# Output-projection waits, the residual add and one weight split around the last self-attention turn

A Trainium2 kernel in raw Bass, reviewed for correctness before it was run.

## The reference

~~~python
import numpy as np
import jax
import jax.numpy as jnp
def _softmax(x, axis=-1):
    return jax.nn.softmax(x, axis=axis)
def _gelu(x):
    return jax.nn.gelu(x, approximate=True)
def _silu(x):
    return jax.nn.silu(x)
def _sigmoid(x):
    return jax.nn.sigmoid(x)
def _layernorm(x, axis=-1, eps=1e-05):
    m = jnp.mean(x, axis=axis, keepdims=True)
    v = jnp.var(x, axis=axis, keepdims=True)
    return (x - m) / jnp.sqrt(v + eps)
def _scatter_add(tgt, idx, src, axis=0):
    return tgt.at[idx].add(src)
def _segment_sum(src, seg, n):
    return jax.ops.segment_sum(src, seg, n)
kernel_name = 'mk_decoder_postln_d1_seqx_r4_9bbc1a'
def setup_inputs(seed: int=0):
    np.random.seed(seed)
    _w = jnp.asarray
    def _rec_inputs():
        import jax
        import jax.numpy as jnp
        _rk = jax.random.key(seed)
        x = 7.22e-05 + 1 * jax.random.normal(jax.random.fold_in(_rk, 1), (8, 256, 512), jnp.float32)
        _lenS = 256 - jax.random.randint(jax.random.fold_in(_rk, 7), (8,), 0, max(1, 256 // 4) + 1, jnp.int32)
        _lenS2 = 256 - jax.random.randint(jax.random.fold_in(_rk, 8), (8,), 0, max(1, 256 // 4) + 1, jnp.int32)
        _ctx_512P = jax.random.normal(jax.random.fold_in(_rk, 11), (8, 16, 128), jnp.float32)
        _ctx_512c = jax.random.dirichlet(jax.random.fold_in(_rk, 511), 0.3 * jnp.ones((16,), jnp.float32), (8, 256))
        _ctx_512t = jnp.einsum('bsk,bkd->bsd', _ctx_512c, _ctx_512P)
        _ctx_512t = _ctx_512t * jax.lax.rsqrt(jnp.mean(jnp.square(_ctx_512t)) + 1e-12) * 0.953939
        ctx_512 = -0.000514642 + 1.00011 * (_ctx_512t + 0.3 * jax.random.normal(jax.random.fold_in(_rk, 611), (8, 256, 128), jnp.float32))
        return (x, ctx_512)
    x, ctx_512 = _rec_inputs()
    def _L0_attn_setup():
        import math
        import jax, jax.numpy as jnp
        import numpy as np
        N_EMBD = 512
        N_HEAD = 16
        N_KV_HEAD = 4
        HEAD_DIM = N_EMBD // N_HEAD
        GROUP = N_HEAD // N_KV_HEAD
        key = jax.random.key(seed)
        ks = jax.random.split(key, 6)
        B, T = (2, 512)
        s = 1.0 / math.sqrt(N_EMBD)
        x = jax.random.normal(ks[0], (B, T, N_EMBD), dtype=jnp.float32)
        Wq = jax.random.normal(ks[1], (N_EMBD, N_HEAD * HEAD_DIM), dtype=jnp.float32) * s
        Wk = jax.random.normal(ks[2], (N_EMBD, N_KV_HEAD * HEAD_DIM), dtype=jnp.float32) * s
        Wv = jax.random.normal(ks[3], (N_EMBD, N_KV_HEAD * HEAD_DIM), dtype=jnp.float32) * s
        Wo = jax.random.normal(ks[4], (N_EMBD, N_EMBD), dtype=jnp.float32) * s
        return {'x': x, 'Wq': Wq, 'Wk': Wk, 'Wv': Wv, 'Wo': Wo}
    _L0_attn_all = _L0_attn_setup()
    _L0_attn_in = {k: v for k, v in _L0_attn_all.items() if k in ('Wq', 'Wk', 'Wv', 'Wo')}
    del _L0_attn_all
    def _L0_xattn_setup():
        import jax, jax.numpy as jnp
        import numpy as np
        B, S, H, NH, L = (2, 512, 512, 16, 128)
        HD = H // NH
        key = jax.random.key(seed)
        k1, k2, k3, k4, k5 = jax.random.split(key, 5)
        scale = 0.02
        return {'q': jax.random.normal(k1, (B, S, H), dtype=jnp.float32), 'latent_kv': jax.random.normal(k2, (B, S, L), dtype=jnp.float32), 'Wq': jax.random.normal(k3, (H, H), dtype=jnp.float32) * scale, 'Wkv_expand': jax.random.normal(k4, (2 * H, L), dtype=jnp.float32) * scale, 'Wout': jax.random.normal(k5, (H, H), dtype=jnp.float32) * scale}
    _L0_xattn_all = _L0_xattn_setup()
    _L0_xattn_in = {k: v for k, v in _L0_xattn_all.items() if k in ('Wq', 'Wkv_expand', 'Wout')}
    del _L0_xattn_all
    def _L0_ffn_setup():
        import jax, jax.numpy as jnp
        import numpy as np
        import math
        B, S, D = (2, 512, 512)
        P = 4
        PW = 2
        L = 2
        STD = 0.02
        EPS = 1e-05
        def _layer_norm(x, g, b):
            m = jnp.mean(x, axis=-1, keepdims=True)
            v = jnp.mean(jnp.square(x - m), axis=-1, keepdims=True)
            return (x - m) * jax.lax.rsqrt(v + EPS) * g + b
        key = jax.random.key(seed)
        ks = jax.random.split(key, 16)
        n = lambda k, shape: jax.random.normal(k, shape, dtype=jnp.float32) * STD
        inp = {'x': jax.random.normal(ks[0], (B, S, D), dtype=jnp.float32), 'amp_w': n(ks[1], (D, D)), 'amp_b': jnp.zeros((D,), jnp.float32), 'ph_w': n(ks[2], (D, D)), 'ph_b': jnp.zeros((D,), jnp.float32), 'ent_w': n(ks[3], (L, D, P * D)), 'ent_b': jnp.zeros((L, P * D), jnp.float32), 'ent_pw': n(ks[4], (L, P * D, D)), 'ent_pb': jnp.zeros((L, D), jnp.float32), 'path_w': n(ks[5], (L, PW, D, D)), 'path_b': jnp.zeros((L, PW, D), jnp.float32), 'phase': jax.random.normal(ks[6], (L, PW, D), dtype=jnp.float32), 'ln3_g': jnp.ones((L, D), jnp.float32), 'ln3_b': jnp.zeros((L, D), jnp.float32), 'ln4_g': jnp.ones((L, D), jnp.float32), 'ln4_b': jnp.zeros((L, D), jnp.float32)}
        return inp
    _L0_ffn_all = _L0_ffn_setup()
    _L0_ffn_in = {k: v for k, v in _L0_ffn_all.items() if k in ('amp_w', 'amp_b', 'ph_w', 'ph_b', 'ent_w', 'ent_b', 'ent_pw', 'ent_pb', 'path_w', 'path_b', 'phase', 'ln3_g', 'ln3_b', 'ln4_g', 'ln4_b')}
    del _L0_ffn_all
    return {'x': x, 'ctx_512': ctx_512, 'L0_attn_Wq': _L0_attn_in['Wq'], 'L0_attn_Wk': _L0_attn_in['Wk'], 'L0_attn_Wv': _L0_attn_in['Wv'], 'L0_attn_Wo': _L0_attn_in['Wo'], 'L0_xattn_Wq': _L0_xattn_in['Wq'], 'L0_xattn_Wkv_expand': _L0_xattn_in['Wkv_expand'], 'L0_xattn_Wout': _L0_xattn_in['Wout'], 'L0_ffn_amp_w': _L0_ffn_in['amp_w'], 'L0_ffn_amp_b': _L0_ffn_in['amp_b'], 'L0_ffn_ph_w': _L0_ffn_in['ph_w'], 'L0_ffn_ph_b': _L0_ffn_in['ph_b'], 'L0_ffn_ent_w': _L0_ffn_in['ent_w'], 'L0_ffn_ent_b': _L0_ffn_in['ent_b'], 'L0_ffn_ent_pw': _L0_ffn_in['ent_pw'], 'L0_ffn_ent_pb': _L0_ffn_in['ent_pb'], 'L0_ffn_path_w': _L0_ffn_in['path_w'], 'L0_ffn_path_b': _L0_ffn_in['path_b'], 'L0_ffn_phase': _L0_ffn_in['phase'], 'L0_ffn_ln3_g': _L0_ffn_in['ln3_g'], 'L0_ffn_ln3_b': _L0_ffn_in['ln3_b'], 'L0_ffn_ln4_g': _L0_ffn_in['ln4_g'], 'L0_ffn_ln4_b': _L0_ffn_in['ln4_b']}
def reference(x, ctx_512, L0_attn_Wq, L0_attn_Wk, L0_attn_Wv, L0_attn_Wo, L0_xattn_Wq, L0_xattn_Wkv_expand, L0_xattn_Wout, L0_ffn_amp_w, L0_ffn_amp_b, L0_ffn_ph_w, L0_ffn_ph_b, L0_ffn_ent_w, L0_ffn_ent_b, L0_ffn_ent_pw, L0_ffn_ent_pb, L0_ffn_path_w, L0_ffn_path_b, L0_ffn_phase, L0_ffn_ln3_g, L0_ffn_ln3_b, L0_ffn_ln4_g, L0_ffn_ln4_b):
    import jax
    import jax.numpy as jnp
    def _L0_attn_ref(x, Wq, Wk, Wv, Wo):
        import math
        import jax, jax.numpy as jnp
        import numpy as np
        N_EMBD = 512
        N_HEAD = 16
        N_KV_HEAD = 4
        HEAD_DIM = N_EMBD // N_HEAD
        GROUP = N_HEAD // N_KV_HEAD
        B, T, _ = x.shape
        q = (x @ Wq).reshape(B, T, N_HEAD, HEAD_DIM).transpose(0, 2, 1, 3)
        k = (x @ Wk).reshape(B, T, N_KV_HEAD, HEAD_DIM).transpose(0, 2, 1, 3)
        v = (x @ Wv).reshape(B, T, N_KV_HEAD, HEAD_DIM).transpose(0, 2, 1, 3)
        k = jnp.repeat(k, GROUP, axis=1)
        v = jnp.repeat(v, GROUP, axis=1)
        scale = 1.0 / math.sqrt(HEAD_DIM)
        att = jnp.einsum('bhqd,bhkd->bhqk', q, k) * scale
        causal = jnp.tril(jnp.ones((T, T), dtype=bool))
        att = jnp.where(causal[None, None], att, -jnp.inf)
        att = jax.nn.softmax(att, axis=-1)
        y = jnp.einsum('bhqk,bhkd->bhqd', att, v)
        y = y.transpose(0, 2, 1, 3).reshape(B, T, N_EMBD)
        return y @ Wo
    def _L0_xattn_ref(q, latent_kv, Wq, Wkv_expand, Wout):
        import jax, jax.numpy as jnp
        import numpy as np
        B, S, H, NH, L = (2, 512, 512, 16, 128)
        HD = H // NH
        b, sq, _ = q.shape
        sk = latent_kv.shape[1]
        qp = q @ Wq.T
        kv = latent_kv @ Wkv_expand.T
        k, v = jnp.split(kv, 2, axis=-1)
        qh = qp.reshape(b, sq, NH, HD).transpose(0, 2, 1, 3)
        kh = k.reshape(b, sk, NH, HD).transpose(0, 2, 1, 3)
        vh = v.reshape(b, sk, NH, HD).transpose(0, 2, 1, 3)
        inv_sqrt_d = 1.0 / jnp.sqrt(jnp.float32(HD))
        scores = jnp.einsum('bhqd,bhkd->bhqk', qh, kh) * inv_sqrt_d
        causal = jnp.tril(jnp.ones((sq, sk), dtype=bool))
        scores = jnp.where(causal, scores, jnp.finfo(scores.dtype).min)
        attn = jax.nn.softmax(scores, axis=-1)
        out = jnp.einsum('bhqk,bhkd->bhqd', attn, vh)
        out = out.transpose(0, 2, 1, 3).reshape(b, sq, H)
        return out @ Wout.T
    def _L0_ffn_ref(x, amp_w, amp_b, ph_w, ph_b, ent_w, ent_b, ent_pw, ent_pb, path_w, path_b, phase, ln3_g, ln3_b, ln4_g, ln4_b):
        import jax, jax.numpy as jnp
        import numpy as np
        import math
        B, S, D = (2, 512, 512)
        P = 4
        PW = 2
        L = 2
        STD = 0.02
        EPS = 1e-05
        def _layer_norm(x, g, b):
            m = jnp.mean(x, axis=-1, keepdims=True)
            v = jnp.mean(jnp.square(x - m), axis=-1, keepdims=True)
            return (x - m) * jax.lax.rsqrt(v + EPS) * g + b
        amp = jax.nn.sigmoid(x @ amp_w + amp_b)
        ph = jnp.tanh(x @ ph_w + ph_b) * math.pi
        h = (jnp.cos(ph) + jnp.sin(ph)) * amp
        for l in range(L):
            e = h @ ent_w[l] + ent_b[l]
            ent = e @ ent_pw[l] + ent_pb[l]
            h = _layer_norm(h + ent, ln3_g[l], ln3_b[l])
            t = jnp.einsum('bsd,pdf->pbsf', h, path_w[l]) + path_b[l][:, None, None, :]
            mod = jnp.cos(phase[l]) + jnp.sin(phase[l])
            interf = jnp.sum(t * mod[:, None, None, :], axis=0)
            h = _layer_norm(h + interf, ln4_g[l], ln4_b[l])
        return h
    x = _layernorm(x + _L0_attn_ref(x, L0_attn_Wq, L0_attn_Wk, L0_attn_Wv, L0_attn_Wo), axis=-1)
    x = _layernorm(x + _L0_xattn_ref(x, ctx_512, L0_xattn_Wq, L0_xattn_Wkv_expand, L0_xattn_Wout), axis=-1)
    x = _layernorm(x + _L0_ffn_ref(x, L0_ffn_amp_w, L0_ffn_amp_b, L0_ffn_ph_w, L0_ffn_ph_b, L0_ffn_ent_w, L0_ffn_ent_b, L0_ffn_ent_pw, L0_ffn_ent_pb, L0_ffn_path_w, L0_ffn_path_b, L0_ffn_phase, L0_ffn_ln3_g, L0_ffn_ln3_b, L0_ffn_ln4_g, L0_ffn_ln4_b), axis=-1)
    return x
_drawn_inputs = setup_inputs
def setup_inputs(seed=0):
    import zlib
    import numpy as np
    out = dict(_drawn_inputs(seed))
    spreads = {'L0_ffn_amp_b': (0.0, 0.1),
     'L0_ffn_ph_b': (0.0, 0.1),
     'L0_ffn_ent_b': (0.0, 0.1),
     'L0_ffn_ent_pb': (0.0, 0.1),
     'L0_ffn_path_b': (0.0, 0.1),
     'L0_ffn_ln3_g': (1.0, 0.2),
     'L0_ffn_ln3_b': (0.0, 0.1),
     'L0_ffn_ln4_g': (1.0, 0.2),
     'L0_ffn_ln4_b': (0.0, 0.1)}
    factors = {'L0_xattn_Wq': 21.679}
    for name, (base, spread) in spreads.items():
        noise = np.random.default_rng([zlib.crc32(name.encode()), seed]).standard_normal(out[name].shape)
        drawn = base * np.exp(spread * noise) if base else spread * noise
        out[name] = jnp.asarray(drawn.astype(out[name].dtype))
    for name, factor in factors.items():
        out[name] = (out[name] * factor).astype(out[name].dtype)
    return out
~~~

## The kernel before

This version passed the check below.

Parts that the change does not touch are left out, as marked.

~~~python
from contextlib import ExitStack
import concourse.bass as bass
from concourse import mybir
F32 = mybir.dt.float32
F32R = mybir.dt.float32r
BF16 = mybir.dt.bfloat16
ALU = mybir.AluOpType
ACT = mybir.ActivationFunctionType
AX = mybir.AxisListType
P = 128
B, S, D = 8, 256, 512
L = 128
NH, HD = 16, 32
NKV = 4
KT = D // P
TT = S // P
HG = P // HD
NG = NH // HG
EW = 4 * D
ET = EW // P
NL, NP = 2, 2
BT = 4
NB = B * S // (BT * P)
EPS = 1e-5
SCALE = HD ** -0.5
MASKED = -1e30
SQRT_HALF = 0.5 ** 0.5
PI = 3.141592653589793
N_COLS = 2 * KT + 2 * (2 * NL - 1) * KT + NL * KT
MOD_LINKS = 12
KV = NKV * HD
OFF_K = 0
OFF_V = OFF_K + KT * KV
OFF_Q = OFF_V + KT * KV
OFF_WO = OFF_Q + KT * D
W_ATT = OFF_WO + KT * D
OFF_CKV, OFF_CQ, OFF_COUT = 0, OFF_Q, OFF_WO
OFF_AMP, OFF_PH = 0, KT * D
OFF_ENT = [0, 2 * KT * D]
OFF_PATH = [KT * D, 3 * KT * D]
W_FFN = 4 * KT * D
# ... lines 42 to 71 left out
class Banks:
# ... lines 73 to 80 left out
    def wait_drained(self, name):
        self.eng.wait_ge(self.plan.drained[self.plan.bank(name)], self.plan.value(self.it, name))
    def filled(self, name, ins):
        ins.then_inc(self.plan.full[self.plan.bank(name)], 1)
    def drain(self, name, ins):
        ins.then_inc(self.plan.drained[self.plan.bank(name)], 1)
def wait_alone(eng, sem, value, s_passed):
    eng.wait_ge(sem, value)
    eng.sem_inc(s_passed, 1)
def split_products(t, out, lhs, rhs, kts, first=True, last=True):
    for n, k in enumerate(kts):
        for m, (a, b) in enumerate(((0, 0), (0, 1), (1, 0))):
# ... lines 93 to 95 left out
def build(nc, A):
    with ExitStack() as whole:
        def sem(name):
            return whole.enter_context(nc.semaphore(name))
        def sb(ctx, name, shape, dt=F32):
            return ctx.enter_context(nc.sbuf_tensor(name, shape, dt))
        banks = [whole.enter_context(nc.psum_tensor(f"bank{i}", [P, 512], F32)) for i in range(8)]
# ... lines 103 to 134 left out
class Turn:
    def __init__(self, before, own, after, base, r=None, stride=0, last=False):
        self.last = last
        self.before, self.own, self.after = before, own, after
        self.base, self.r, self.stride = base, r, stride
        self.par = base % 2
        self.unit, self.units = 0, 0
    def lin(self, per, off=0):
        const = per * self.base + off
        return const if self.r is None else self.r * (per * self.stride) + const
    def groups(self, first, per=1, off=0):
        return self.lin(per * NG, per * (first + 1) + off)
    def steps(self):
# ... lines 148 to 225 left out
NO_PRODUCT = ("sp", "gs")
GATES = ("ph", "amp")
UNITS_OF_STEP = 3
PROLOGUE = [("sk", 0)] + [("sq", i) for i in range(NG)]
SINE_BEHIND = ("sk", 0)
SPLIT = ("sk", "sq", "ck", "cq", "x1t", "xt")
STACKED = ("sk", "sq", "ck", "cq")
P_BANKS = (3, 4)
T_BANKS, O_BANK = (5, 6), 7
S_BANKS = (0, 1, 2)
R_BANKS = P_BANKS + T_BANKS + (O_BANK,) + S_BANKS
class Products:
# ... lines 238 to 266 left out
    def value(self, t, name):
        bank, n = t.at[name]
        return n if t.r is None else t.r * t.per[bank] + n
    def tile(self, t, name, banks):
        return banks[R_BANKS[t.at[name][0]]]
    def wait_free(self, eng, t, name):
# ... lines 273 to 288 left out
    def wait_drained(self, eng, t, name):
        eng.wait_ge(self.drained[t.at[name][0]], self.value(t, name))
    def filled(self, t, name, ins):
        ins.then_inc(self.full[t.at[name][0]], 1)
    def drain(self, t, name, ins):
        ins.then_inc(self.drained[t.at[name][0]], 1)
LOADS = 3 * 16
def attention_phase(nc, ctx, sb, sem, A, banks, zone, zone_raw, acc, ident, s_const, s_passed, ffn):
# ... lines 297 to 299 left out
    K3 = 3 * HD
    q3 = sb(ctx, "q3", [P, NG, HG, S], F32R)
    k3 = sb(ctx, "k3", [P, NG // 2, HG, 2, S], F32R)
    oT = sb(ctx, "oT", [P, 2, 2, NG, S], F32R)
    stage = sb(ctx, "stage", [P, HG, 2, S], F32R)
    kstage = sb(ctx, "kstage", [P, 2, 2 * S], F32R)
    x1b = sb(ctx, "x1b", [P, TT, D])
    RR = 3
    raw = sb(ctx, "raw", [P, RR, 2, D])
    PW = S // 2 + S
    UNITS = "ABC"
# ... lines 311 to 318 left out
    def W(h, first, n):
        tile, off = next((tile, off) for tile, off in ((w_o, OFF_WO), (w_q, OFF_Q), (w_kv, 0)) if first >= off)
        return tile[:, h, first - off:first - off + n]
    GR = 2 * RR
    gate_raw = raw[:, :, :, :].rearrange("p k z d -> p (k z) d")
# ... lines 324 to 326 left out
    WQ = 16
    WROWS = KT * P // WQ
# ... lines 329 to 362 left out
    s_O, s_rT, s_o = sem("s_O"), sem("s_rT"), sem("s_o")
    s_oh, s_os = sem("s_oh"), sem("s_os")
    s_bn, s_agg = sem("s_bn"), sem("s_agg")
    s_var, s_rstd, s_norm = sem("s_var"), sem("s_rstd"), sem("s_norm")
# ... lines 367 to 372 left out
    selfs = [Turn("self", "self", "self", 1), Turn("self", "self", "self", 2)]
    last_self = Turn("self", "self", "cross", B - 1)
    first_cross = Turn("self", "cross", "cross", B)
    crosses = [Turn("cross", "cross", "cross", n, last=n == 2 * B - 2) for n in range(B + 1, 2 * B - 1)]
    last_cross = Turn("cross", "cross", None, 2 * B - 1)
    flush = Turn("cross", None, None, 2 * B)
    ROUNDS = (B - 2) // 2
    unit_at, unit_turn = 0, {}
    for ts in ([first], selfs, [last_self], [first_cross], *([t] for t in crosses), [last_cross], [flush]):
        for t in ts:
            if len(ts) == 2:
# ... lines 384 to 391 left out
    def every_turn(eng, body):
        body(first)
        with eng.Fori(0, ROUNDS) as r:
            for t in selfs:
                t.r = r
                body(t)
        body(last_self)
        body(first_cross)
        for t in crosses:
# ... lines 401 to 403 left out
    U = len(UNITS)
# ... lines 405 to 413 left out
    PARKED = 2 + KT
    PARKING = [2 * 4 * D + 2 * D, 2 * 4 * D + 3 * D] + [KT * KV + n * D for n in range(KT)]
    PARKED_FREE = 2
# ... lines 417 to 419 left out
        if n < PARKED:
            return zone_raw[:, PARKING[n]:PARKING[n] + D], s_wring[n], 16
        return x1b[:, n % 2, :], s_wring[PARKED + n % 2], 16 * ((n - PARKED) // 2 + 1)
    def gate_piece(g):
        return (g + OFF_PH // D) % (2 * KT)
    def piece_of(n):
        name, k, _ = CROSS_PIECES[n]
        return A[name][:, k * D:(k + 1) * D] if name == "w_ckv" else A[name][k * P:(k + 1) * P, :]
    s_whi, s_wlo, s_plo = sem("s_whi"), sem("s_wlo"), sem("s_plo")
    def by_columns(tile, i):
        return tile.rearrange("p (k n) -> p k n", k=KT)[:, :, i * P:(i + 1) * P]
    def by_rows(n, off):
        return [(s_wraw[n], [W(h, off + c, D) for h in range(2)], w_raw[n][:, c:c + D]) for c in range(0, w_raw[n].shape[1], D)]
    def raw_query(i):
        return w_raw["w_q"][:, i * D:(i + 1) * D]
    SELF_PIECES = by_rows("w_k", OFF_K) + [(s_wq[i], [by_columns(w_q[:, h, :], i) for h in range(2)], raw_query(i).rearrange("p (k n) -> p k n", k=KT)) for i in range(KT)] + \
                  by_rows("w_v", OFF_V) + by_rows("w_o", OFF_WO)
    CROSS_PIECES = [("w_ckv", 0, OFF_CKV)] + [("w_cq", c, OFF_CQ + c * D) for c in range(KT)] + [("w_ckv", 1, OFF_CKV + D)] + \
                   [("w_cout", c, OFF_COUT + c * D) for c in range(KT)]
    KEYS, QUERIES, VALUES, OUTPUTS = 1, 1 + KT, 2 + KT, 2 + 2 * KT
    C_KEYS, C_QUERIES, C_VALUES, C_OUTPUTS = OUTPUTS + 1, OUTPUTS + 1 + KT, OUTPUTS + 2 + KT, OUTPUTS + 2 + 2 * KT
    BY_GPSIMD = range(C_KEYS, C_QUERIES)
    LAST_OUTPUTS = range(OUTPUTS - 2, OUTPUTS)
    def split_at(t, i, early):
        if t is first and i >= 2 and not early:
            return VALUES + 2 * (i - 2), VALUES + 2 * (i - 1)
        if t is last_self:
            return {(0, False): (OUTPUTS, C_KEYS + 2), (1, False): (C_KEYS + 2, C_QUERIES), (2, True): (C_QUERIES, C_VALUES)}.get((i, early), (0, 0))
        if t is first_cross and i >= 2 and not early:
            return C_VALUES + 2 * (i - 2), C_VALUES + 2 * (i - 1)
        return 0, 0
    if True:
        def sync(q):
            xT_of = A["xT"].rearrange("(k p) (b s) -> b p k s", p=P, b=B)
            ctx_of = A["ctxT"].rearrange("p (b s) -> b p s", b=B)
            x_of, x1_of, x2_of = (A[n].rearrange("b (t p) d -> b p t d", p=P) for n in ("x", "x1", "x2"))
            def load_weights(n):
                k = w_raw[n].shape[1] // A[n].shape[1]
                q.dma_start(w_raw[n].rearrange("p (k n) -> p k n", k=k), A[n].rearrange("(k p) n -> p k n", p=P)).then_inc(s_wraw[n], 16)
            def load_piece(n):
                if n >= PARKED + 2:
                    wait_alone(q, s_wlo, OUTPUTS + n - 2 + 1, s_passed)
                home, s_home, _ = piece_home(n)
                q.dma_start(home, piece_of(n)).then_inc(s_home, 16)
            def load_row(row):
                if row >= RR:
                    wait_alone(q, s_flo, row - RR + 1, s_passed)
                    wait_alone(q, s_fb, row - RR + 1, s_passed)
                l, kt = divmod(row, ET)
                for z, n in enumerate(("ent_wT", "ent_pw")):
                    q.dma_start(raw[:, row % RR, z, :], A[n][l, kt * P:(kt + 1) * P, :]).then_inc(s_fraw[row % RR], 16)
            def load_gate(g):
                if g < GR:
                    wait_alone(q, s_flo, NL * ET, s_passed)
                    wait_alone(q, s_fb, NL * ET, s_passed)
# ... lines 475 to 485 left out
            def path_index(t):
                return t.par, (t.base // 2 if t.r is None else t.r + t.base // 2)
            def load_path(t):
                wait_alone(q, s_pst, t.lin(16), s_passed)
# ... lines 490 to 511 left out
            def stack_q(t, name, n):
# ... lines 513 to 515 left out
                if n.base > 0:
                    wait_alone(q, s_S, n.lin(U * NG, U * (i + 1 - NG)), s_passed)
                for row, part in enumerate((0, 1, 0)):
                    q.dma_start(q3[row:K3:3, i, :, :].bitcast(F32), stage[:, i, part, :].bitcast(F32)).then_inc(s_qst[i], 16)
            def stack_k(t, name, n):
# ... lines 521 to 523 left out
                if kind == "sk" and n.base > 1:
                    wait_alone(q, s_S, n.lin(U * NG, -U * NG), s_passed)
                if kind == "ck":
                    wait_alone(q, s_S, n.lin(U * NG, U * (2 * i + 2 - NG)), s_passed)
                for row, part in enumerate((0, 0, 1)):
                    rows = slice(row, K3, 3)
                    if kind == "sk":
                        q.dma_start(k3[rows, n.par, :, 1, :].bitcast(F32), kstage[:, part, 0:S].bitcast(F32)).then_inc(s_kst, 16)
                    else:
                        q.dma_start(k3[rows, i, :, :, :].rearrange("p j g s -> p j (g s)").bitcast(F32), kstage[:, part, :].bitcast(F32)).then_inc(s_kst, 16)
# ... lines 534 to 547 left out
            def body(t):
                if t in (first_cross, crosses[0]):
                    if t is first_cross:
                        pr.wait_full(q, last_self, ("x1t", TT - 1))
                        q.sem_inc(s_passed, 1)
                    else:
# ... lines 554 to 558 left out
                def between(i):
# ... lines 560 to 585 left out
                    if i == 1 and t.own == "self" and t.after == "self" and t is not first:
                        load_path(t)
                    if t is last_self and i == 0:
                        load_path(t)
                    if t is last_self and i == 1:
                        wait_alone(q, s_xs, B, s_passed)
                        for row in range(RR - 1):
# ... lines 593 to 622 left out
                    if t is flush and i == 1:
                        wait_alone(q, s_O, t.lin(NG), s_passed)
                        ffn.load_stage(q, 2)
                        ffn.load_path_bias(q)
# ... lines 627 to 647 left out
        def gpsimd(g):
# ... lines 649 to 666 left out
            HALF = D // 2
# ... lines 668 to 765 left out
            M = 1.5 * 2 ** 23
# ... lines 767 to 783 left out
        def scalar(s):
# ... lines 785 to 794 left out
            def hi(t, name, out, scale=1.0):
                pr.wait_full(s, t, name)
                src = pr.tile(t, name, banks)[:, 0:512 if len(out.shape) == 3 else out.shape[1]]
# ... lines 798 to 800 left out
            def values(t, name, out):
                pr.wait_full(s, t, name)
                pr.drain(t, name, s.activation(out, pr.tile(t, name, banks)[:, 0:out.shape[1]], ACT.Copy))
# ... lines 804 to 831 left out
            def row_hi(row):
                if row == 0:
                    s.wait_ge(s_wlo, OUTPUTS + PARKED)
                if row == 3:
                    s.wait_ge(s_pc, B)
# ... lines 837 to 841 left out
            def gate(m):
# ... lines 843 to 846 left out
                pr.drain(t_ph, ("ph", m), ffn.phase(s, m, pr.tile(t_ph, ("ph", m), banks)))
# ... lines 848 to 850 left out
                pr.drain(t_amp, ("amp", m), ffn.amplitude(s, m, pr.tile(t_amp, ("amp", m), banks)))
                ffn.h0_hi(s, m, m + 1)
            xT_of = A["xT"].rearrange("(k p) (b s) -> b p k s", p=P, b=B)
            H = KT // 2
# ... lines 855 to 871 left out
            def body(t):
# ... lines 873 to 879 left out
                def step(i):
                    def exponentials(u):
                        if t.turned(i):
                            s.wait_ge(s_T, t.groups(i - 2, U, u + 1))
                        s.wait_ge(s_max, t.groups(i - 1, U, u + 1))
                        heads = range(HG) if u == 0 else range(2 * (u - 1), 2 * u)
                        width, qt = (P, 0) if u == 0 else (S, 1)
# ... lines 887 to 890 left out
                    def copy(u):
                        s.wait_ge(s_T, t.groups(i - 2, U, u + 1))
                        bank = banks[T_BANKS[(U * (i - 1) + u) % 2]]
                        if u == 0:
                            if t.closed(i):
                                s.wait_ge(s_O, t.groups(i - 2))
                            out, src = probT[:, :, 0:P], bank[:, :].rearrange("p (j q) -> p j q", j=HG)
                        else:
# ... lines 899 to 905 left out
                for i in range(t.steps()):
                    step(i)
                    weights(*split_at(t, i, True))
                    for name in t.fillers(i):
                        if name[0] not in GATES:
                            projection(t, name)
                    if t is first_cross and i == 2:
                        pr.wait_full(s, t, ("wo", TT - 1))
                    weights(*split_at(t, i, False))
                    if t is last_cross and i == NG - 1:
                        s.preload_act_table_set("silu_and_others")
                    if t is flush and i == 0:
# ... lines 918 to 930 left out
        def vector(v):
            def weights(first, last):
                for n in range(first, last):
                    if n < OUTPUTS:
                        _, (hi, to), src = SELF_PIECES[n]
                    else:
                        (hi, to), src = (W(h, CROSS_PIECES[n - OUTPUTS][2], D) for h in range(2)), piece_home(n - OUTPUTS)[0]
                    if n in BY_GPSIMD or n in LAST_OUTPUTS:
                        continue
                    v.wait_ge(s_whi, n + 1)
                    done = 1
                    if n == OUTPUTS:
                        v.wait_ge(s_plo, len(LAST_OUTPUTS))
                        done += len(LAST_OUTPUTS)
                    if n - 1 == BY_GPSIMD[-1]:
                        v.wait_ge(s_plo, len(LAST_OUTPUTS) + len(BY_GPSIMD))
                        done += len(BY_GPSIMD)
                    v.tensor_tensor(to, src, hi.bitcast(F32), ALU.subtract).then_inc(s_wlo, done)
            def lo(t, name, hi, out, scale=1.0):
                pr.wait_hi(v, t, name)
                src = pr.tile(t, name, banks)[:, 0:512 if len(out.shape) == 3 else out.shape[1]]
# ... lines 952 to 954 left out
            def projection(t, name):
# ... lines 956 to 962 left out
                elif kind == "x1t":
                    x1T = xT[:, 1 - t.par, :, :, i * P:(i + 1) * P]
                    lo(t, name, x1T[:, 0, :, :], x1T[:, 1, :, :])
                elif kind == "xt":
# ... lines 967 to 972 left out
                elif kind == "sv":
                    pr.wait_full(v, t, name)
                    pr.drain(t, name, v.tensor_copy(vT, pr.tile(t, name, banks)[:, 0:S]))
                    pr.wait_drained(v, t, name)
                    v.sem_inc(s_vT, 1)
                elif kind == "vt":
                    pr.wait_full(v, t, name)
                    pr.drain(t, name, v.tensor_copy(sv[:, t.par, :, :], pr.tile(t, name, banks)[:, 0:S].rearrange("p (t k) -> p t k", t=TT)))
# ... lines 981 to 996 left out
            def add_unit(t, name):
# ... lines 998 to 1000 left out
                if chunk == 0:
                    if l:
                        v.wait_ge(s_fd[m], 16 * l)
                    ins = v.tensor_copy(acc[:, m, :], pr.tile(t, name, banks)[:, :])
                elif chunk < ET // 2 - 1:
                    pr.wait_drained(v, unit_turn[n - KT], ("fu", n - KT))
                    ins = v.tensor_tensor(acc[:, m, :], pr.tile(t, name, banks)[:, :], acc[:, m, :], ALU.add)
                else:
                    pr.wait_drained(v, unit_turn[n - KT], ("fu", n - KT))
                    ins = v.tensor_tensor_reduce(acc[:, m, :], pr.tile(t, name, banks)[:, :], acc[:, m, :], scale=1.0, scalar=0.0, op0=ALU.add, op1=ALU.add,
# ... lines 1011 to 1023 left out
            H = KT // 2
# ... lines 1025 to 1032 left out
            def body(t):
                def maxima(i, u):
                    wait_alone(v, s_S, t.groups(i - 1, U, u + 1), s_passed)
                    width, qt = (P, 0) if u == 0 else (S, 1)
                    for c, j in enumerate(range(HG) if u == 0 else range(2 * (u - 1), 2 * u)):
# ... lines 1038 to 1040 left out
                    ins.then_inc(s_max, 1)
                def probT_tile(i, u):
                    v.wait_ge(s_T, t.groups(i - 1, U, u + 1))
                    bank = banks[T_BANKS[(U * i + u) % 2]]
                    v.tensor_copy(probT[:, 2 * (u - 1):2 * u, P:PW], bank[:, :].rearrange("p (j q) -> p j q", j=2)).then_inc(s_cp[u], 1)
                def reciprocals(i):
                    v.wait_ge(s_exp, t.groups(i, U))
                    v.reciprocal(rden[:, i % 2, :, :], den[:, i % 2, :, :]).then_inc(s_rden, 1)
                def output(i):
                    n = t.groups(i)
                    v.wait_ge(s_O, n)
                    bank = banks[O_BANK]
                    v.tensor_copy(rT[:, i % 2, :], bank[:, S:2 * S]).then_inc(s_rT, 1)
                    v.wait_ge(s_rT, n)
                    if t.before or i >= 2:
                        v.wait_ge(s_os, t.groups(i - 2))
                    v.tensor_tensor(o32[:, i % 2, :], bank[:, 0:S], rT[:, i % 2, :], ALU.mult).then_inc(s_o, 1)
                def step(i):
                    for u in range(U):
                        if t.scored(i):
                            maxima(i, u)
                        if u == 0 and t.turned(i):
                            reciprocals(i - 1)
                        if u == 0 and t.closed(i):
                            output(i - 2)
                        if u not in t.copied_by_scalar() and t.turned(i):
                            probT_tile(i - 1, u)
                def add_and_measure(name):
                    kind, i = name
                    n = t.lin(TT, i + 1 - TT)
                    pr.wait_full(v, t, name)
                    v.wait_ge(s_x, t.lin(16))
                    ins = v.tensor_tensor(xres[:, i, :], pr.tile(t, name, banks)[:, :], xres[:, i, :], ALU.add)
                    pr.drain(t, name, ins)
                    pr.wait_drained(v, t, name)
                    v.bn_stats(stats[:, i, :], xres[:, i, :]).then_inc(s_bn, 1)
                    wait_alone(v, s_bn, n, s_passed)
                    v.bn_aggr(mv[:, i, :], stats[:, i, :]).then_inc(s_agg, 1)
                    return n, i
                def normalise(n, i):
                    v.wait_ge(s_rstd, n)
                    v.tensor_scalar(xres[:, i, :], xres[:, i, :], mv[:, i, 0:1], rstd[:, i, 1:2], ALU.subtract, ALU.mult).then_inc(s_norm, 1)
                def gate(m):
                    pr.wait_drained(v, last_cross if m == 0 else flush, ("amp", m))
                    ffn.h0(v, m, m + 1)
                ready = None
                for i in range(t.steps()):
                    step(i)
                    if t is flush and i == 1:
                        ffn.stage_lo(v, 0)
                        gate(1)
                        ffn.centre(v)
                        gate(2)
                    if ready and not (t is last_self and i == 2):
                        normalise(*ready)
                        ready = None
                    weights(*split_at(t, i, True))
                    for name in t.fillers(i):
                        if name[0] in ("wo", "wout"):
                            done, ready = ready, add_and_measure(name)
                            if done:
                                normalise(*done)
                        elif name[0] not in GATES:
                            projection(t, name)
                    if ready and i == t.steps() - 1:
                        normalise(*ready)
                    weights(*split_at(t, i, False))
                    if t is flush and i == 0:
                        ffn.half_columns(v)
                        ffn.bias_partials(v, 1)
                        gate(0)
                    if t is flush and i == 1:
                        gate(3)
                        ffn.stage_lo(v, 1)
                        v.wait_ge(s_os, t.lin(NG))
                        v.wait_ge(s_fd[KT], 16 * NL)
            every_turn(v, body)
        def tensor(t_):
            def free(t, name):
                pr.wait_free(t_, t, name)
                i, bank = t.slot.get(name, 0), R_BANKS[t.at[name][0]]
                if bank in T_BANKS and t.own and (t.before or i > 0):
                    t_.wait_ge(s_cp[t.borrowed_unit(name)], t.groups(i - 1))
                if bank == O_BANK and t.closed(i):
                    t_.wait_ge(s_o, t.groups(i - 2))
                if bank in S_BANKS:
                    t_.wait_ge(s_exp, t.groups(-2, U, bank + 1))
            def feature_major(t, name, w, src, kts, at=0):
                free(t, name)
                pr.filled(t, name, split_products(t_, pr.tile(t, name, banks)[:, 0:S], w, src, kts))
            def token_major(t, name, src, w, kts, width):
                free(t, name)
                pr.filled(t, name, split_products(t_, pr.tile(t, name, banks)[:, 0:width], src, w, kts))
            def weight(off, h, row, first_, n):
                return W(h, off + row * D + first_, n)
            def project_out(t, name, off):
                kind, i = name
                par = 1 - t.par
                free(t, name)
                if i == 0:
                    t_.wait_ge(s_os, t.lin(NG))
                pr.filled(t, name, split_products(t_, pr.tile(t, name, banks)[:, :], lambda h, c: oT[:, par, h, c, i * P:(i + 1) * P],
                                                  lambda h, c: weight(off, h, c, 0, D), range(KT)))
            def fused(t, name):
                n = name[1]
                chunk, m = n // KT, n % KT
                row, cols = 2 * chunk, slice(m * P, (m + 1) * P)
                starts = chunk % (ET // 2) == 0
                free(t, name)
                t_.wait_ge(s_flo, row + 2)
                bank = pr.tile(t, name, banks)
                ins = split_products(t_, bank[:, :], lambda h, k: tiles[:, (row + k) % 4, h, 0, cols],
                                     lambda h, k: tiles[:, (row + k) % 4, h, 1, :], range(2), last=not starts)
                if starts:
                    ins = t_.matmul(bank[:, cols], ident[:, :], ident[:, :], start=False, stop=True, skip_group_check=True)
                pr.filled(t, name, ins)
            def projection(t, name):
                kind, i = name
                tok, own, nxt = slice(i * P, (i + 1) * P), t.par, 1 - t.par
                if kind == "sk" and t is pro:
                    free(t, name)
                    out = pr.tile(t, name, banks)[:, 0:S]
                    for kts, s_lo in (((0, 1), s_x0l), ((2, 3), s_xs)):
                        t_.wait_ge(s_lo, 1)
                        ins = split_products(t_, out, lambda h, c: W(h, OFF_K + c * KV, KV), lambda h, c: xT[:, nxt, h, c, :], kts,
                                             first=kts[0] == 0, last=kts[-1] == KT - 1)
                    pr.filled(t, name, ins)
                elif kind == "sk":
                    t_.wait_ge(s_xs, t.lin(1, 2))
                    feature_major(t, name, lambda h, c: W(h, OFF_K + c * KV, KV), lambda h, c: xT[:, nxt, h, c, :], range(KT))
                elif kind == "sv":
                    par = own if i else nxt
                    if i:
                        t_.wait_ge(s_wlo, VALUES)
                    else:
                        t_.wait_ge(s_xs, t.lin(1, 2))
                    feature_major(t, name, lambda h, c: W(h, OFF_V + c * KV, KV), lambda h, c: xT[:, par, h, c, :], range(KT))
                elif kind == "vt":
                    t_.wait_ge(s_vT, t.lin(1, 1))
                    free(t, name)
                    for u in range(TT):
                        ins = t_.transpose(pr.tile(t, name, banks)[:, u * KV:(u + 1) * KV], vT[:, u * P:(u + 1) * P], ident[:, :])
                    pr.filled(t, name, ins)
                elif kind in ("sq", "cq"):
                    par, off = nxt if i < 2 or t is pro else own, OFF_Q if kind == "sq" else OFF_CQ
                    if kind == "cq" and i == 0:
                        for u in range(TT):
                            pr.wait_drained(t_, t, ("x1t", u))
                    feature_major(t, name, lambda h, c: weight(off, h, c, i * P, P), lambda h, c: xT[:, par, h, c, :], range(KT))
                elif kind == "ck":
                    if i == 0:
                        t_.wait_ge(s_cs, t.lin(1, 2 - B))
                    free(t, name)
                    for g in (0, 1):
                        ins = split_products(t_, pr.tile(t, name, banks)[:, g * S:(g + 1) * S], lambda h, c: weight(OFF_CKV, h, 0, (2 * i + g) * P, P),
                                             lambda h, c: ctxT[:, h, :], [0], first=g == 0)
                    pr.filled(t, name, ins)
                elif kind == "cv":
                    token_major(t, name, lambda h, c: ctxT[:, h, tok], lambda h, c: weight(OFF_CKV, h, 1, 0, D), [0], D)
                elif kind == "fu":
                    fused(t, name)
                elif kind == "wo":
                    project_out(t, name, OFF_WO)
                elif kind == "wout":
                    project_out(t, name, OFF_COUT)
                elif kind == "x1t":
# ... lines 1207 to 1209 left out
                    for c in range(KT):
                        ins = t_.transpose(pr.tile(t, name, banks)[:, c * P:(c + 1) * P], x1b[:, i, c * P:(c + 1) * P], ident[:, :])
                    pr.filled(t, name, ins)
                elif kind == "xt":
                    if i < TT:
# ... lines 1215 to 1219 left out
                    for c in range(KT):
                        ins = t_.transpose(pr.tile(t, name, banks)[:, c * P:(c + 1) * P], src[:, c * P:(c + 1) * P], ident[:, :])
                    pr.filled(t, name, ins)
                elif kind in GATES:
                    if i == 0:
# ... lines 1225 to 1228 left out
                    pr.filled(t, name, gate_products(t_, pr.tile(t, name, banks), gates, xT, kind, i))
# ... lines 1230 to 1233 left out
            def body(t):
                def stacked(i):
                    t_.wait_ge(s_qst[i], t.lin(LOADS, LOADS))
                    if t.own == "self":
                        g = 2 * t.par + 1
                        if i == 0:
                            t_.wait_ge(s_kst, t.lin(LOADS, LOADS))
# ... lines 1241 to 1245 left out
                def scores(i, u, kh, qh):
                    bank = banks[u]
                    if t.turned(i):
                        t_.wait_ge(s_exp, t.groups(i - 2, U, u + 1))
                    width, at = (P, 0) if u == 0 else (S, P)
                    heads = list(range(HG) if u == 0 else range(2 * (u - 1), 2 * u))
                    for c, j in enumerate(heads):
                        ins = t_.matmul(bank[:, c * width:(c + 1) * width], qh[:, j, at:at + P], kh[:, j, 0:width], start=c == 0, stop=c == len(heads) - 1, skip_group_check=True)
                    ins.then_inc(s_S, 1)
                def transposes(i, u):
                    t_.wait_ge(s_exp, t.groups(i - 1, U, u + 1))
                    if u == 2:
                        t_.wait_ge(s_cp[0], t.groups(i))
                    elif t.before or i > 0:
                        t_.wait_ge(s_cp[u + 1], t.groups(i - 1))
                    if u < 2:
                        pr.wait_past(t_, t, i + 1, T_BANKS[(U * i + u) % 2])
# ... lines 1263 to 1266 left out
                def outputs(i):
                    n = t.groups(i)
                    bank = banks[O_BANK]
                    g = i % NG
                    own = t.group_kind(i)
                    par = t.par if i >= 0 else 1 - t.par
                    for u in range(U):
                        t_.wait_ge(s_cp[u], n)
                    if t.before or i > 0:
                        t_.wait_ge(s_o, t.groups(i - 1))
                    pr.wait_past(t_, t, i + 2, O_BANK)
                    if i == 0 and own == "self":
# ... lines 1279 to 1282 left out
                    for kt in range(2):
                        for j in range(HG):
                            v_ = cv[:, kt, HD * (HG * g + j):HD * (HG * g + j + 1)] if own == "cross" else sv[:, par, kt, HD * j:HD * (j + 1)]
                            t_.matmul(bank[HD * j:HD * (j + 1), kt * P:S], v_, probT[:, j, kt * S:S + kt * P],
                                      start=kt == 0, stop=kt == 1, skip_group_check=True)
                    t_.wait_ge(s_wide, n)
                    for qt in range(TT):
                        ins = t_.transpose(bank[:, S + qt * P:S + (qt + 1) * P], rwide[:, i % 2, qt, :], ident[:, :])
                    ins.then_inc(s_O, 1)
                for i in range(t.steps()):
# ... lines 1293 to 1301 left out
                    for name in t.fillers(i):
                        if t is last_self and name == ("ck", 0):
                            t_.wait_ge(s_wlo, C_KEYS)
                        if t is last_self and name == ("cq", 0):
                            t_.wait_ge(s_plo, len(LAST_OUTPUTS) + len(BY_GPSIMD))
                        if t is first_cross and name == ("cv", 0):
                            t_.wait_ge(s_wlo, C_VALUES)
                        if name == ("wo", 0):
                            t_.wait_ge(s_plo, len(LAST_OUTPUTS))
                        if name in (("wo", 0), ("wout", 0)):
                            t_.wait_ge(s_wlo, OUTPUTS - len(LAST_OUTPUTS) if name[0] == "wo" else C_OUTPUTS)
                        if name[0] not in NO_PRODUCT:
                            projection(t, name)
# ... lines 1315 to 1327 left out
LAYERS = 2 * NL
TURNED = LAYERS - 1
_SCALAR = ("hi0", "sq0", "sq1", "hi1", "sq2", "sq3", "hi2", "hi3", "sum", "root", "square")
_VECTOR = ("lo0", "lo1", "half", "pair", "total", "lo2", "rest", "lo3", "newton", "inverse")
SCALAR_STEPS = (_SCALAR, _SCALAR, ("hi0", "hi1", "sq0", "hi2", "hi3", "sq1", "sq2", "sq3"))
VECTOR_STEPS = (_VECTOR, _VECTOR, ("lo0", "lo1", "lo2", "lo3", "half", "pair", "total", "mean"))
# ... lines 1334 to 1346 left out
class FeedForward:
# ... lines 1348 to 1423 left out
    def load_path_bias(self, q):
        q.dma_start(self.last_bias, self.A["path_bias"][1].partition_broadcast(P)).then_inc(self.s_pbias, 16)
        q.dma_start(self.path_bias, self.A["path_bias"][0].rearrange("(k p) -> p k", p=P), allow_slow_non_contiguous=True).then_inc(self.s_pbias, 16)
    def wait_columns(self, s):
        s.wait_ge(self.s_cols, 16)
# ... lines 1429 to 1530 left out
def ffn_phase(sem, A, banks, zone, ident, s_passed, ffn, scores_free, stored):
# ... lines 1532 to 1544 left out
    LN = 2 * BT
    NORMS = [0] + [u for i in range(BT - 1) for u in (BT + i, i + 1)] + [LN - 1]
    LAST_NORMS = [0, 1, 2, BT, 3, BT + 1, BT + 2, BT + 3]
    norms = [NORMS] * (NB - 1) + [LAST_NORMS]
    number = [{u: n + 1 for n, u in enumerate(order)} for order in norms]
    BY_GPSIMD = BT // 2
# ... lines 1551 to 1555 left out
    BANKS = T_BANKS + (O_BANK,) + P_BANKS + S_BANKS
# ... lines 1557 to 2016 left out
def kernel(**inputs):
# ... lines 2018 to 2021 left out
    A = {n: nc.dram_tensor(f"in_{n}", v.shape, mybir.dt.from_np(v.dtype), kind="ExternalInput").ap() for n, v in arrays.items()}
    A["out"] = nc.dram_tensor("out", (B, S, D), F32, kind="ExternalOutput").ap()
    for n, shape in (("x1", (B, S, D)), ("x2", (B, S, D)), ("fd", (NL, 2, P, KT + 1, D)), ("mod", (NL, NP, KT, P)), ("path_bias", (NL, D))):
        A[n] = nc.dram_tensor(n, shape, F32, kind="Internal").ap()
# ... lines 2026 to 2029 left out
~~~

## The change

The output projection starts on the three head groups of the previous turn that are already split. It waits for the fourth group only before that group's three products, so the tensor engine does not idle behind the last group's normalisation. In step 2 of the last self turn, the residual add of the second token tile runs ahead of the other drains, and its statistics keep their old place. The split of the cross-attention value weights moves behind that step's drains on the engines that carry it out.

~~~diff
--- before.py
+++ after.py
@@ -443,9 +443,9 @@
     def split_at(t, i, early):
         if t is first and i >= 2 and not early:
             return VALUES + 2 * (i - 2), VALUES + 2 * (i - 1)
         if t is last_self:
-            return {(0, False): (OUTPUTS, C_KEYS + 2), (1, False): (C_KEYS + 2, C_QUERIES), (2, True): (C_QUERIES, C_VALUES)}.get((i, early), (0, 0))
+            return {(0, False): (OUTPUTS, C_KEYS + 2), (1, False): (C_KEYS + 2, C_QUERIES), (2, False): (C_QUERIES, C_VALUES)}.get((i, early), (0, 0))
         if t is first_cross and i >= 2 and not early:
             return C_VALUES + 2 * (i - 2), C_VALUES + 2 * (i - 1)
         return 0, 0
     if True:
@@ -1064,15 +1064,17 @@
                         if u == 0 and t.closed(i):
                             output(i - 2)
                         if u not in t.copied_by_scalar() and t.turned(i):
                             probT_tile(i - 1, u)
-                def add_and_measure(name):
+                def add(name):
                     kind, i = name
-                    n = t.lin(TT, i + 1 - TT)
                     pr.wait_full(v, t, name)
                     v.wait_ge(s_x, t.lin(16))
                     ins = v.tensor_tensor(xres[:, i, :], pr.tile(t, name, banks)[:, :], xres[:, i, :], ALU.add)
                     pr.drain(t, name, ins)
+                def measure(name):
+                    kind, i = name
+                    n = t.lin(TT, i + 1 - TT)
                     pr.wait_drained(v, t, name)
                     v.bn_stats(stats[:, i, :], xres[:, i, :]).then_inc(s_bn, 1)
                     wait_alone(v, s_bn, n, s_passed)
                     v.bn_aggr(mv[:, i, :], stats[:, i, :]).then_inc(s_agg, 1)
@@ -1094,11 +1096,16 @@
                     if ready and not (t is last_self and i == 2):
                         normalise(*ready)
                         ready = None
                     weights(*split_at(t, i, True))
+                    early = t is last_self and i == 2
+                    if early:
+                        add(("wo", 1))
                     for name in t.fillers(i):
                         if name[0] in ("wo", "wout"):
-                            done, ready = ready, add_and_measure(name)
+                            if not early:
+                                add(name)
+                            done, ready = ready, measure(name)
                             if done:
                                 normalise(*done)
                         elif name[0] not in GATES:
                             projection(t, name)
@@ -1136,12 +1143,14 @@
             def project_out(t, name, off):
                 kind, i = name
                 par = 1 - t.par
                 free(t, name)
-                if i == 0:
-                    t_.wait_ge(s_os, t.lin(NG))
-                pr.filled(t, name, split_products(t_, pr.tile(t, name, banks)[:, :], lambda h, c: oT[:, par, h, c, i * P:(i + 1) * P],
-                                                  lambda h, c: weight(off, h, c, 0, D), range(KT)))
+                for groups in (range(NG - 1), range(NG - 1, NG)):
+                    if i == 0:
+                        t_.wait_ge(s_os, t.lin(NG, groups[-1] + 1 - NG))
+                    ins = split_products(t_, pr.tile(t, name, banks)[:, :], lambda h, c: oT[:, par, h, c, i * P:(i + 1) * P],
+                                         lambda h, c: weight(off, h, c, 0, D), groups, first=groups[0] == 0, last=groups[-1] == NG - 1)
+                pr.filled(t, name, ins)
             def fused(t, name):
                 n = name[1]
                 chunk, m = n // KT, n % KT
                 row, cols = 2 * chunk, slice(m * P, (m + 1) * P)
~~~

## The check

The check is the build for the chip, then a run in the instruction-level simulator with its race detector on. The run must end, and the outputs must be finite and agree with the reference within bounds. The ways it can end:

A. it passes
B. a data race: two accesses to the same memory (SBUF, PSUM or DRAM) that nothing orders, a PSUM bank conflict among them
C. a semaphore race: a wait that different increments can meet, or an increment or clear that is not ordered with a wait and can change what the wait sees
D. deadlock or hang: instructions wait on each other for ever, whether the build finds the cycle, the simulator stops, or the run times out
E. NaN or inf turns up in an output or on the way
F. wrong values: finite, but they differ from the reference by more than the check allows
G. a read of memory that was never written or still holds another tile's data, or an access out of bounds
H. the build refuses the kernel: no space, an operand or instruction that the hardware rules do not allow, or a check of the builder such as low-precision accumulation
I. the chip stops the program with an error

## The review, before the run

**Projection split.** `oT` is `[P, 2, 2, NG, S]` and `KT == NG == 4`, so the contraction index `c` is the head group. The first pass uses `range(3)` and waits for `t.lin(NG, 2 + 1 - 4)`, which is `4*base - 1`. The second waits for `4*base`.
- For base 1 the values are 3 and 4. For the flush turn, base 16, they are 63 and 64.
- In the loop turns the register term is unchanged and only the constant drops by one.
- `s_os` counts one per group. The vector engine already relies on intermediate values through `v.wait_ge(s_os, t.groups(i - 2))`, and `4*base - 1` is such a value, `t.groups(-2)`.
- Tile `i == 1` follows `i == 0` on the same queue, so it needs no wait of its own.

**Accumulation.** `first=groups[0] == 0` and `last=groups[-1] == NG - 1` put the start flag on the first of twelve products and the stop flag on the last. The Trainium skill's PSUM page says a start clears the written-bits and later products add where they are set, so a wait in mid-group is harmless. The `sk` product of the prologue is already split this way. `pr.filled` stays on the final matmul, so `full` still rises once.

**Did the old, stronger wait also protect the bank?** `free` runs first and is unchanged. It covers the previous user, `s_cp` for a borrowed transpose bank, `s_o` for the output bank and `s_exp` for a score bank. In the flush turn the `s_cp` test is skipped because `t.own` is None. There, `outputs(-1)` has already waited for every `s_cp[u]`.

**Weight move.** `C_QUERIES, C_VALUES` is 15 to 16, one piece: the second half of `w_ckv`.
- The scalar and vector loops shown both call `split_at`, so both move it together. `s_whi` reaches 16 later, then `s_wlo` goes from 11 by `done = 5` to 16.
- The visible waits for 16 are `("cv", 0)` in `first_cross` and `row_hi(0)`.
- `("cq", 0)` needs only `s_plo >= 6`, which rests on pieces 8, 9 and 11 to 14. Their high halves come earlier.
- A `row_hi(0)` inside step 2 of `last_self` would now block the scalar engine on its own later work. Rows 0 and 1 are only loaded from `i == 1` of that turn, which makes a first use in `first_cross` or later more likely. The filler list is not shown.

**Early add.** `add(("wo", 1))` needs that name to be in `fillers(2)` of `last_self`, with `("wo", 0)` earlier. The old guard `not (t is last_self and i == 2)` fits this: a `ready` tile is carried into step 2 and normalised after the second tile. If `("wo", 0)` were also in step 2, its add would be skipped.

The add now precedes the drains of whatever fillers stand before `wo 1`, while the tensor engine keeps the list order. That closes a cycle in at least two cases:
- `wo 1` reuses the bank of an earlier filler of the same step.
- `x1t` and then `cq 0` stand before it in that step, since `cq 0` waits with `pr.wait_drained(t_, t, ("x1t", u))`.

Five banks outside the scores are available, and the borrowed-bank waits (`s_cp`, `s_o`) are met by `step(2)`, which the vector engine runs first. With two or three fillers per step, distinct banks are likely. This is the place that deserves the least trust.

**Add to measure.** `measure` keeps `pr.wait_drained` before `bn_stats` and `wait_alone(v, s_bn, ...)` before `bn_aggr`. The same-engine read-after-write therefore stays ordered by semaphore, as the skill's VectorE page requires. `s_bn` and `s_agg` are still raised in tile order. `xres[:, 1, :]` is guarded by `s_x`, and the delayed normalise touches `xres[:, 0, :]`. `drained` is counted per bank, so an early drain of one bank cannot satisfy another bank's wait.

**Shapes and numerics.** Operands, dtypes and product order are unchanged, and so is the floating-point result. `measure` still returns `n, i`.

Chances: A 66%, B 6%, C 4%, D 17%, E 1%, F 3%, G 1%, H 2%, I 0%.

Forecast: A.

## The result

The version deadlocked.

~~~text
DeadlockException: Deadlock detected!
simulate(): machine quiescent with 44 timeline(s) still parked — deadlock:
  core 0 I-1486: parked on SemWait { wait: SyncWait { sync_type: semaphore, id: 131, ant_name: Some("s_fhi"), wait_mode: sem_ge_imm, wait_value: Some(1), wait_reg: None }, receive_overhead_ns: 35 }
  core 0 I-1487: parked on DeviceAcquire { device: Engine { engine: Pool, component: WAIT_STAGE }, role: OTHER, parts: DeviceParts { mask: 65535, mode: 0 } }
  core 0 I-1488: parked on DeviceAcquire { device: Engine { engine: Pool, component: WAIT_STAGE }, role: OTHER, parts: DeviceParts { mask: 65535, mode: 0 } }
  core 0 I-1489: parked on DeviceAcquire { device: Engine { engine: Pool, component: WAIT_STAGE }, role: OTHER, parts: DeviceParts { mask: 65535, mode: 0 } }
  core 0 I-1491: parked on DeviceAcquire { device: Engine { engine: Pool, component: WAIT_STAGE }, role: OTHER, parts: DeviceParts { mask: 65535, mode: 0 } }
  core 0 I-2770: parked on SemWait { wait: SyncWait { sync_type: semaphore, id: 224, ant_name: Some("s_wlo"), wait_mode: sem_ge_imm, wait_value: Some(16), wait_reg: None }, receive_overhead_ns: 4 }
  core 0 I-368: parked on SemWait { wait: SyncWait { sync_type: semaphore, id: 204, ant_name: Some("s1_drained1"), wait_mode: sem_ge_imm, wait_value: Some(33), wait_reg: None }, receive_overhead_ns: 0 }
  core 0 I-4861: parked on SemWait { wait: SyncWait { sync_type: semaphore, id: 223, ant_name: Some("s_whi"), wait_mode: sem_ge_imm, wait_value: Some(16), wait_reg: None }, receive_overhead_ns: 11 }
  core 0 I-8402: parked on DeviceAcquire { device: Engine { engine: PE, component: WAIT_STAGE }, role: OTHER, parts: DeviceParts { mask: 65535, mode: 0 } }
  core 0 I-8402: parked on SemWait { wait: SyncWait { sync_type: semaphore, id: 179, ant_name: Some("s_cpA"), wait_mode: sem_ge_imm, wait_value: Some(31), wait_reg: None }, receive_overhead_ns: 29 }
  core 0 I-8403: parked on DeviceAcquire { device: Engine { engine: PE, component: WAIT_STAGE }, role: OTHER, parts: DeviceParts { mask: 65535, mode: 0 } }
  core 0 I-8404: parked on DeviceAcquire { device: Engine { engine: PE, component: WAIT_STAGE }, role: OTHER, parts: DeviceParts { mask: 65535, mode: 0 } }
  core 0 I-8405: parked on DeviceAcquire { device: Engine { engine: PE, component: WAIT_STAGE }, role: OTHER, parts: DeviceParts { mask: 65535, mode: 0 } }
  core 0 I-8407: parked on DeviceAcquire { device: Engine { engine: PE, component: WAIT_STAGE }, role: OTHER, parts: DeviceParts { mask: 65535, mode: 0 } }
[cut]
~~~

## The repair

A later version passed the same check. Against the failing version:

~~~diff
--- before.py
+++ after.py
@@ -438,19 +438,19 @@
                    [("w_cout", c, OFF_COUT + c * D) for c in range(KT)]
     KEYS, QUERIES, VALUES, OUTPUTS = 1, 1 + KT, 2 + KT, 2 + 2 * KT
     C_KEYS, C_QUERIES, C_VALUES, C_OUTPUTS = OUTPUTS + 1, OUTPUTS + 1 + KT, OUTPUTS + 2 + KT, OUTPUTS + 2 + 2 * KT
     BY_GPSIMD = range(C_KEYS, C_QUERIES)
     LAST_OUTPUTS = range(OUTPUTS - 2, OUTPUTS)
     def split_at(t, i, early):
         if t is first and i >= 2 and not early:
             return VALUES + 2 * (i - 2), VALUES + 2 * (i - 1)
         if t is last_self:
-            return {(0, False): (OUTPUTS, C_KEYS + 2), (1, False): (C_KEYS + 2, C_QUERIES), (2, False): (C_QUERIES, C_VALUES)}.get((i, early), (0, 0))
+            return {(0, False): (OUTPUTS, C_KEYS + 2), (1, False): (C_KEYS + 2, C_QUERIES)}.get((i, early), (0, 0))
         if t is first_cross and i >= 2 and not early:
             return C_VALUES + 2 * (i - 2), C_VALUES + 2 * (i - 1)
         return 0, 0
     if True:
         def sync(q):
             xT_of = A["xT"].rearrange("(k p) (b s) -> b p k s", p=P, b=B)
             ctx_of = A["ctxT"].rearrange("p (b s) -> b p s", b=B)
             x_of, x1_of, x2_of = (A[n].rearrange("b (t p) d -> b p t d", p=P) for n in ("x", "x1", "x2"))
             def load_weights(n):
@@ -901,18 +901,20 @@
                     for u in range(U):
                         if u in t.copied_by_scalar() and t.turned(i):
                             copy(u)
                         if t.scored(i):
                             exponentials(u)
                 for i in range(t.steps()):
                     step(i)
                     weights(*split_at(t, i, True))
                     for name in t.fillers(i):
+                        if t is last_self and name == ("sp", 0):
+                            weights(C_QUERIES, C_VALUES)
                         if name[0] not in GATES:
                             projection(t, name)
                     if t is first_cross and i == 2:
                         pr.wait_full(s, t, ("wo", TT - 1))
                     weights(*split_at(t, i, False))
                     if t is last_cross and i == NG - 1:
                         s.preload_act_table_set("silu_and_others")
                     if t is flush and i == 0:
                         s.wait_ge(s_kst, last_cross.lin(2 * LOADS, LOADS * (B + 2) - 2 * LOADS * B))
@@ -1095,18 +1097,20 @@
                         gate(2)
                     if ready and not (t is last_self and i == 2):
                         normalise(*ready)
                         ready = None
                     weights(*split_at(t, i, True))
                     early = t is last_self and i == 2
                     if early:
                         add(("wo", 1))
                     for name in t.fillers(i):
+                        if t is last_self and name == ("sp", 0):
+                            weights(C_QUERIES, C_VALUES)
                         if name[0] in ("wo", "wout"):
                             if not early:
                                 add(name)
                             done, ready = ready, measure(name)
                             if done:
                                 normalise(*done)
                         elif name[0] not in GATES:
                             projection(t, name)
                     if ready and i == t.steps() - 1:
~~~

## Which parts matter

Each of these was run through the same check:

- only the part of the repair at lines 447 to 447 (from `return {(0, False): (OUTPUTS, C_KEYS + 2), (1, False): (C_KEYS + 2, C_`) of the failing version: deadlocked, as before
- only the part of the repair at lines 910 to 910 (from `if name[0] not in GATES:`) of the failing version: failed with a data race ("RaceCondition: Single-core race (core 0) / READ(x1b) without proper synchronization with prior op WRITE(x1b) that updates s_wring6 to 16, but this READ only waited on s_wring6 >= 0. The prior op is SDMA packets on HWDGE queue of SP (qSPDynamicHW) engines 0,1,2,3,4,5,6,7,8,9,10,11,12,13,14,15 (#210 on engine 0). / Prior Instruction I-433 :  SP DMACopy out=[dt.float32@x1b_set:[[1024, 128], [1, 512]]] in=[dt.float32@in_w_cout_set:[[512, 128], [1, 512]]] queue=qSPDynamicHW mode=Copy oob_is_err=True cce_op=AluOpType.bypass single_packet=False ant_dge_precooke")
- only the part of the repair at lines 1104 to 1104 (from `if name[0] in ("wo", "wout"):`) of the failing version: deadlocked, as before
- the repair without its part at lines 447 to 447 (from `return {(0, False): (OUTPUTS, C_KEYS + 2), (1, False): (C_KEYS + 2, C_`) of the failing version: failed with a data race ("RaceCondition: Single-core race (core 0) / WRITE(w_kv) without proper synchronization with prior op WRITE(w_kv) which is DVE instruction #771, but this WRITE is only synchronized with DVE instructions through #768. / Prior Instruction I-4860 : DVE TensorTensor out=[dt.float32r@w_kv_set+1536:[[2048, 128], [1, 512]]] in=[dt.float32@zone_raw_set+2048:[[8192, 128], [1, 512]], dt.float32@w_kv_set+512:[[2048, 128], [1, 512]]] op=AluOpType.subtract  update:S[s_wlo]+=5")
- the repair without its part at lines 910 to 910 (from `if name[0] not in GATES:`) of the failing version: deadlocked, as before
- the repair without its part at lines 1104 to 1104 (from `if name[0] in ("wo", "wout"):`) of the failing version: deadlocked, as before

## Why

**The fault.** It is the `split_at` entry for `last_self`, changed from `(2, True): (C_QUERIES, C_VALUES)` to `(2, False): (C_QUERIES, C_VALUES)`. The scalar engine's loop calls `weights(*split_at(t, i, True))`, then runs its fillers, then calls `weights(*split_at(t, i, False))`. The change therefore moves one weight piece from before the step's fillers to after them.

**The numbers.** With `KT = 4`, `OUTPUTS` is 10, `C_QUERIES` 15 and `C_VALUES` 16, so the moved range is piece 15. Its high half brings `s_whi` to 16. Its low half on the vector engine waits `v.wait_ge(s_whi, n + 1)`, which is 16, and raises `s_wlo` from 11 by `done = 5` to 16. `row_hi(0)` on the scalar engine begins with `s.wait_ge(s_wlo, OUTPUTS + PARKED)`, which is 10 + 6 = 16.

**The cycle, in code order.**
- The scalar engine finishes `step(2)` of `last_self` and enters that step's fillers. There `row_hi(0)` waits for `s_wlo >= 16`.
- Its own late `weights(15, 16)`, the source of `s_whi = 16`, stands after that loop.
- The vector engine has passed its fillers and waits in its late `weights` for `s_whi >= 16`. Only after that would it raise `s_wlo` to 16.

The scalar engine thus waits, through the vector engine, for work later in its own queue.

**The message.** It shows a wait for `s_wlo >= 16` (I-2770) and one for `s_whi >= 16` (I-4861). The tensor engine waits for `s_cpA >= 31`. For `last_self`, base 7, `groups(2)` is 28 + 3 = 31. Unit A of group 2 is copied in the scalar engine's `step(3)`, which it never reaches. The Pool wait on `s_fhi >= 1` fits a first high half that `row_hi(0)` never produces, but that code is left out.

The filler list is not printed, yet the step can be deduced. The version before ran with the piece ahead of step 2's fillers, and this one fails with it behind them. `row_hi(0)` must lie between, and the repair's `("sp", 0)` hook fits.

**The repair and its parts.** It deletes the late entry and calls `weights(C_QUERIES, C_VALUES)` just before `("sp", 0)` on both engines.
- The scalar call alone gets past the cycle. That run failed later on a read of `x1b` holding a `w_cout` piece, and pieces from 16 on are split only in `first_cross`. In that run the late entry made the scalar engine split piece 15 a second time, still in `last_self`; a surplus `s_whi` increment releasing a reader one piece early would explain the race.
- The vector call alone deadlocks, because the scalar half is still late.
- Deleting the entry alone deadlocks, because nobody splits piece 15.
- Without the scalar call, or without the vector call, one half of piece 15 is missing and it deadlocks.
- Without the deletion, the vector engine writes `w_kv` twice, and the tool reports a race on that write.

So the cure is the scalar half ahead of `row_hi(0)`. The vector call and the deletion keep each half split exactly once. The order is really cured, not merely silenced. Restoring `(2, True)` in this version is a smaller candidate, not run.

The split `project_out` and the `add`/`measure` pair are unchanged in the passing version and play no part.

**Not settled.** Which engine holds I-368 on `s1_drained1 >= 33` is not shown, though it falls within the same stop.

## On a chip

It would hang on a chip too: the waits are ordinary semaphore waits in the program, and the scalar engine's queue cannot reach the split that would release it. This rests on the code and on the Trainium skill's Debugging Trainium Hangs page, which lists unsatisfiable semaphore waits as a cause of hangs; no chip run is shown.

## The review in hindsight

The review found the mechanism and then set it aside. It wrote: "A `row_hi(0)` inside step 2 of `last_self` would now block the scalar engine on its own later work." It continued: "Rows 0 and 1 are only loaded from `i == 1` of that turn, which makes a first use in `first_cross` or later more likely." That second step was an assumption, and it points the wrong way: a load in step 1 suits a first use in step 2.

The filler list is left out, so certainty was not available, but the printed code leaned toward the hang. In the old `split_at`, this piece was the only one marked early. On the scalar engine the only thing between the early and the late call in that step is the filler loop. `OUTPUTS + PARKED` equals `C_VALUES`, both 16, so `row_hi(0)` waits for exactly the piece that was moved. A sole exception with a matching wait value is strong evidence that a filler of that step needed it.

Most of its worry about D went to the early add, which the passing version keeps. Its accounts of `project_out`, of the 11 to 16 step of `s_wlo`, and of add to measure agree with the passing repair.

## What to carry to other kernels

When a change moves work later in an engine's queue, list every wait that the work's semaphore value satisfies, and check whether one of them now stands earlier in the same queue, also by way of another engine. Treat a lone exception in a schedule table as a sign of a dependency, and compare its resulting count with the wait values in the code it used to precede. When work is moved, check that each part still runs exactly once: here the runs in which a half of the piece was never split hung, and the two that kept the old entry beside the new scalar call ended in races.
